# A change to a kernel

A Trainium2 kernel in raw Bass. Each change is traced through the code before it is run; then its result is given, and at the end why.

## The inputs

From the reference program:

~~~python
kernel_name = 'mk_flamingo_gated_d4_seqx_r8_059d29'
~~~

The reference program's inputs, by name, type and shape:

~~~text
x: float32 [16, 128, 128]
ctx_1024: float32 [16, 128, 128]
mask_BxS2_bk0: bool [16, 128]
mask_BxSxS2_ik1: int32 [16, 128, 128]
g_xattn: float32 [4]
g_ffn: float32 [4]
L0_xattn_wq: float32 [128, 128]
L0_xattn_wk: float32 [128, 128]
L0_xattn_wv: float32 [128, 128]
L0_xattn_wo: float32 [128, 128]
L0_ffn_router_w: float32 [8, 128]
L0_ffn_router_b: float32 [8]
L0_ffn_expert_w: float32 [8, 128, 128]
L0_ffn_expert_b: float32 [8, 128]
L1_xattn_Wq: float32 [1024, 128]
L1_xattn_Wk: float32 [1024, 128]
L1_xattn_Wv: float32 [1024, 128]
L1_xattn_Wu: float32 [128, 1024]
L1_xattn_bu: float32 [128]
L1_xattn_qn_w: float32 [64]
L1_xattn_qn_b: float32 [64]
L1_xattn_kn_w: float32 [64]
L1_xattn_kn_b: float32 [64]
L1_ffn_Wr: float32 [128, 8]
L1_ffn_br: float32 [8]
L1_ffn_W_up: float32 [4, 128, 341]
L1_ffn_b_up: float32 [4, 341]
L1_ffn_W_down: float32 [8, 341, 128]
L1_ffn_b_down: float32 [8, 128]
L2_xattn_Wq: float32 [128, 1024]
L2_xattn_Wkv: float32 [128, 2048]
L2_xattn_Wout: float32 [1024, 128]
L2_xattn_b_out: float32 [128]
L2_ffn_gate_w1: float32 [128, 128]
L2_ffn_gate_b1: float32 [128]
L2_ffn_gate_w2: float32 [8, 128]
L2_ffn_gate_b2: float32 [8]
L2_ffn_W1: float32 [512, 128]
L2_ffn_b1: float32 [512]
L2_ffn_W2: float32 [128, 512]
L2_ffn_b2: float32 [128]
L2_ffn_TW1: float32 [8, 512, 128]
L2_ffn_Tb1: float32 [8, 512]
L2_ffn_TW2: float32 [8, 128, 512]
L2_ffn_Tb2: float32 [8, 128]
L3_xattn_gamma: float32 [128]
L3_xattn_beta: float32 [128]
L3_ffn_Wq: float32 [128, 128]
L3_ffn_Wk: float32 [128, 128]
L3_ffn_Wv: float32 [128, 128]
L3_ffn_Wo: float32 [128, 128]
L3_ffn_bo: float32 [128]
L3_ffn_Wr: float32 [128, 8]
L3_ffn_We1: float32 [8, 128, 512]
L3_ffn_be1: float32 [8, 512]
L3_ffn_We2: float32 [8, 512, 128]
L3_ffn_be2: float32 [8, 128]
L3_ffn_ln1_g: float32 [128]
L3_ffn_ln1_b: float32 [128]
L3_ffn_ln2_g: float32 [128]
L3_ffn_ln2_b: float32 [128]
~~~

## The kernel

This version passes the check below. Parts that the changes do not touch are left out, as marked.

~~~python
from contextlib import ExitStack
import numpy as np
import concourse.bass as bass
from concourse import mybir
F32 = mybir.dt.float32
I32 = mybir.dt.int32
U32 = mybir.dt.uint32
U8 = mybir.dt.uint8
BF16 = mybir.dt.bfloat16
ALU = mybir.AluOpType
ACT = mybir.ActivationFunctionType
AX = mybir.AxisListType
B, S, D = 16, 128, 128
H = 16
E = 8
# ... lines 16 to 19 left out
def await_count(engine, semaphore, count):
    engine.wait_ge(semaphore, count)
    if not isinstance(count, int):
        engine.nop(nofuse=True)
class Item:
    def __init__(self, turn, offset, unroll, total):
        self.turn, self.offset, self.unroll = turn, offset, unroll
        self.number = turn * unroll + offset
        self.alive = not isinstance(turn, int) or 0 <= self.number < total
# ... lines 29 to 31 left out
        self.total = total
    def reached(self):
        return min(self.number + 1, self.total) if isinstance(self.turn, int) else self.number + 1
    def batches(self, size):
        count = self.turn * (self.unroll // size) + (self.offset + 1) // size
        return max(0, min(count, self.total // size)) if isinstance(self.turn, int) else count
    def slot(self, buffers):
        return self.offset % buffers
    def part(self, parts):
        return self.turn * (self.unroll // parts) + self.offset // parts, self.offset % parts
    def older_than(self, k):
        return not isinstance(self.turn, int) or self.number >= k
def sweep(engine, total, unroll, depth, body):
    head = min(-(-(depth + max(2, unroll)) // unroll) * unroll, total)
    def step(turn, phase):
        body(lambda lag: Item(turn, phase - lag, unroll, total))
    for n in range(head):
        step(n // unroll, n % unroll)
    if total > head:
        with engine.Fori(head // unroll, total // unroll) as turn:
            for phase in range(unroll):
                step(turn, phase)
    for n in range(total, total + depth):
        step(n // unroll, n % unroll)
def col(tensor, index, width=128):
    if isinstance(index, int):
        return tensor[:, index * width:(index + 1) * width]
    return tensor[:, bass.ds(index * width, width)]
class Norm:
    def __init__(self, nc, ctx, name, shared, eps=EPS):
# ... lines 62 to 80 left out
    def rstd(self, act, item):
        n, v = item.number, self.stats[:, item.slot(2), 7:8]
        await_count(act, self.spread, n + 1)
        act.activation(v, v, ACT.Ln, bias=self.k.eps5[:, 0:1]).then_inc(self.logged, 1)
        await_count(act, self.logged, n + 1)
        act.activation(v, v, ACT.Exp, scale=-0.5).then_inc(self.rstd_ready, 1)
    def normalise(self, dve, item):
# ... lines 88 to 91 left out
        dve.tensor_scalar(self.xn[:, p, :], col(self.k.X, n), self.stats[:, p, 6:7],
                          self.stats[:, p, 7:8], ALU.subtract, ALU.mult).then_inc(self.normed, 1)
    def transpose(self, pe, item, out):
        await_count(pe, self.normed, item.number + 1)
        pe.transpose(out, self.xn[:, item.slot(2), :], self.k.ident[:, :]).then_inc(self.turned, 1)
    def keep(self, dve, item, out):
        await_count(dve, self.turned, item.number + 1)
        dve.tensor_scalar(col(self.k.XNT, item.number), out, 1.0, None, ALU.mult).then_inc(self.kept, 1)
def stage_input_norm(nc, k):
    with ExitStack() as ctx:
# ... lines 102 to 105 left out
        block = ctx.enter_context(nc.Block(no_gpsimd_drain=True))
        @block.vector
        def _(dve):
            def normalise(q):
# ... lines 110 to 115 left out
            for q in range(4):
                dve.wait_ge(k.loaded[f"x{q}"], 16)
# ... lines 118 to 121 left out
            dve.wait_ge(k.loaded["consts"], 16)
        @block.scalar
        def _(act):
            act.preload_act_table_set(LOG_EXP)
            act.wait_ge(k.consts_ready, 2)
            for q in range(4):
                v = moments[:, 4 * q:4 * q + 4, 1]
                act.wait_ge(spread, q + 1)
                act.activation(v, v, ACT.Ln, bias=k.eps5[:, 0:1]).then_inc(logged, 1)
                act.wait_ge(logged, q + 1)
                act.activation(v, v, ACT.Exp, scale=-0.5).then_inc(rstd, 1)
            act.wait_ge(k.loaded["gates"], 16)
            act.activation(k.tg[:, :], k.gates[:, :], ACT.Tanh)
def stage_correlation(nc, k):
    with ExitStack() as ctx:
        sem = lambda what: nc.alloc_semaphore(f"cor_{what}")
        sb = lambda what, shape, dt=F32: ctx.enter_context(nc.sbuf_tensor(f"cor_{what}", shape, dt))
# ... lines 139 to 142 left out
        mx, ix = sb("mx", [128, 2, 8]), sb("ix", [128, 2, 8], U32)
# ... lines 144 to 148 left out
        with nc.Block(no_gpsimd_drain=True) as block:
            @block.gpsimd
            def _(pool):
                pool.wait_ge(k.loaded["ctx"], 16)
                def body(at):
# ... lines 154 to 157 left out
                    pool.tensor_copy(xa[:, p, :], col(k.XN, n)).then_inc(copied, 1)
                    pool.tensor_copy(ca[:, p, :], col(k.ctx, n)).then_inc(copied, 1)
                sweep(pool, B, 2, 0, body)
            @block.tensor
            def _(pe):
                pe.wait_ge(k.loaded["dft"], 16)
                pe.wait_ge(k.loaded["w0"], 16)
# ... lines 165 to 198 left out
            def _(act):
                def body(at):
                    b = at(0)
                    if b.alive:
# ... lines 203 to 206 left out
                        act.activation(fqk[:, p, :], k.ps[p][:, :], ACT.Copy).then_inc(spectra_kept, 1)
# ... lines 208 to 247 left out
        w, lag = sb("w", [128, N]), sb("lag", [128, N], I32)
        lagf, tot, hot = sb("lagf", [128, N]), sb("tot", [128, B]), sb("hot", [128, N, 8])
        hot2 = sb("hot2", [128, N, 8])
        rows = sb("rows", [128, B * 8])
# ... lines 252 to 284 left out
        v_done, v_kept, g_done, g_kept = sem("v_done"), sem("v_kept"), sem("g_done"), sem("g_kept")
# ... lines 286 to 374 left out
        last = dve.bn_aggr(moments[:, b, :], stats[:, b, :])
    return last
def router_logits(nc, k, name, weight, bias, expert_bias):
    with ExitStack() as ctx:
# ... lines 379 to 387 left out
        def _(pool):
            pool.wait_ge(k.loaded["small"], 16)
# ... lines 390 to 395 left out
        def _(dve):
            dve.wait_ge(done, B)
            source = k.ps[0][:, 0:B * E].rearrange("p (b e) -> p b e", e=E)
# ... lines 399 to 402 left out
def router_softmax(nc, k, name):
    with ExitStack() as ctx:
        top = ctx.enter_context(nc.sbuf_tensor(f"{name}_top", [128, B], F32))
        chain, shifted, exped = (nc.alloc_semaphore(f"{name}_{what}")
                                 for what in ("chain", "shifted", "exped"))
        block = ctx.enter_context(nc.Block(no_gpsimd_drain=True))
        wide = top[:, :].unsqueeze(2).to_broadcast([128, B, E])
        @block.vector
        def _(dve):
            dve.tensor_reduce(top[:, :], k.logits[:, :, :], AX.X, ALU.max).then_inc(chain, 1)
            dve.wait_ge(chain, 1)
            dve.tensor_tensor(k.logits[:, :, :], k.logits[:, :, :], wide, ALU.subtract).then_inc(shifted, 1)
# ... lines 415 to 424 left out
def gate_biases(nc, k, name):
    with ExitStack() as ctx:
        turned, kept, done = (nc.alloc_semaphore(f"{name}_gates_{what}") for what in ("turned", "kept", "done"))
        block = ctx.enter_context(nc.Block(no_gpsimd_drain=True))
        @block.tensor
        def _(pe):
            pe.transpose(k.ps[0][:, 0:128], k.gate[:, :, :].rearrange("p b e -> p (b e)"), k.ident).then_inc(turned, 1)
# ... lines 432 to 437 left out
        def _(act):
            act.wait_ge(turned, 1)
            act.activation(k.gateT[:, :], k.ps[0][:, 0:128], ACT.Copy).then_inc(kept, 1)
# ... lines 441 to 479 left out
def add_experts_0(nc, k, moments):
    with ExitStack() as ctx:
        sem = lambda what: nc.alloc_semaphore(f"e0_{what}")
        xs = ctx.enter_context(nc.sbuf_tensor("e0_xs", [128, 2, 2, D], F32))
# ... lines 484 to 487 left out
        means, meaned = ctx.enter_context(nc.sbuf_tensor("e0_means", [128, 2 * H], F32)), sem("meaned")
        block = ctx.enter_context(nc.Block(no_gpsimd_drain=True))
        PAIRS = B // 2
        @block.gpsimd
        def _(pool):
            def body(at):
# ... lines 494 to 497 left out
                pool.tensor_copy(xs[:, p, :, :].rearrange("p a d -> p (a d)"),
                                 col(k.XNT, n, 256)).then_inc(staged, 1)
            sweep(pool, PAIRS, 2, 0, body)
        @block.tensor
        def _(pe):
            pe.wait_ge(k.loaded["w1"], 16)
            def body(at):
# ... lines 505 to 507 left out
                for half in range(2):
                    for a in range(2):
                        if i.older_than(1):
                            await_count(pe, summed, 16 * n - 16 + 8 * half + 7 + a)
# ... lines 512 to 518 left out
        def _(dve):
            def body(at):
                i = at(0)
                n = i.number
                for e in range(E):
                    for a in range(2):
# ... lines 525 to 528 left out
                        total = col(k.XN, 2 * n + a)
# ... lines 530 to 542 left out
def gate_column(k, batch, expert):
    flat = k.gate[:, :, :].rearrange("p b e -> p (b e)")
    if isinstance(batch, int):
        return flat[:, batch * E + expert:batch * E + expert + 1]
    return flat[:, bass.ds(batch * E + expert, 1)]
def stage_head_attention(nc, k, name, wq, wk, wv, wo, bias_row, gate, qk_norm=None, key_mask=None):
# ... lines 549 to 568 stand in the diff
        qk_projected, squared, ssq_ready = sem("qk_projected"), sem("squared"), sem("ssq_ready")
        qk_logged, qk_rstd, qk_normed = sem("qk_logged"), sem("qk_rstd"), sem("qk_normed")
        qk_turned, qk_kept = sem("qk_turned"), sem("qk_kept")
        scored, maxed, subtracted, exped = sem("scored"), sem("maxed"), sem("subtracted"), sem("exped")
        p_turned, p_kept = sem("p_turned"), sem("p_kept")
        v_projected, v_kept, weighted = sem("v_projected"), sem("v_kept"), sem("weighted")
        inverted, o_normed, o_turned, o_kept = sem("inverted"), sem("o_normed"), sem("o_turned"), sem("o_kept")
        y_done = sem("y_done")
        norm = Norm(nc, ctx, name, k)
        score_bank, turn_bank = [k.ps[0], k.ps[1]], [k.ps[2], k.ps[3]]
        value_bank, project_bank, qkt_bank, out_bank = k.ps[4], k.ps[5], k.ps[6], k.ps[7]
# ... lines 580 to 586 stand in the diff
                n, p = b.number, b.slot(2)
                if b.older_than(2):
                    await_count(pool, qk_projected, 4 * n - 4)
                pool.tensor_copy(xs[:, p, :], col(k.XNT, n)).then_inc(staged, 1)
                pool.tensor_copy(cs[:, p, :], col(k.ctxT, n)).then_inc(staged, 1)
                if b.older_than(2):
                    await_count(pool, v_projected, 4 * n - 4)
                pool.tensor_copy(cv[:, p, :], col(k.ctxT, n)).then_inc(v_staged, 1)
            sweep(pool, B, 2, 0, body)
        @block.tensor
        def _(pe):
            for w in (name, "bias"):
                pe.wait_ge(k.loaded[w], 16)
            def await_out_bank(at, in_slot=()):
                j = at(lag["turn_o"] + ("turn_o" not in in_slot))
                if not j.before_first:
                    await_count(pe, o_kept, j.reached())
                outputs = at(lag["out"] + ("out" not in in_slot)).batches(4)
                if not isinstance(outputs, int) or outputs > 0:
                    await_count(pe, norm.updated, outputs)
                turned = at(lag["turn_x"] + 1).batches(4)
                if not isinstance(turned, int) or turned > 0:
                    await_count(pe, norm.kept, turned)
# ... lines 610 to 621 stand in the diff
                await_count(pe, qk_normed, i.number + 1)
                if i.older_than(1):
                    await_count(pe, qk_kept, i.number)
                j = at(lag["project_v"])
                if not j.before_first:
                    await_count(pe, v_kept, j.reached())
                for j in range(4):
                    last = pe.transpose(qkt_bank[:, j * 128:(j + 1) * 128],
# ... lines 630 to 657 stand in the diff
                await_count(pe, o_kept, i.number + 1)
                y = out_bank[:, 256:384]
                pe.matmul(y, k.ones[0:1, :], bias_row, start=True, stop=False)
                for j in range(8):
# ... lines 662 to 664 left out
            def project_v(i, at):
# ... lines 666 to 670 left out
                if i.older_than(1):
                    await_count(pe, v_kept, m)
                pe.matmul(qkt_bank[:, 0:256], cv[:, p, :], wv[:, g * 256:(g + 1) * 256], start=True,
                          stop=True).then_inc(v_projected, 1)
            def turn_p(i):
# ... lines 676 to 683 left out
            def project_qk(i):
                m, (b, g), p = i.number, i.part(4), (i.offset // 4) % 2
                await_count(pe, staged, 2 * b + 2)
                if i.older_than(1):
                    await_count(pe, qk_normed if qk_norm is not None else qk_kept, m)
                source, weight = (xs, wq) if g < 2 else (cs, wk)
                half = g % 2
                if qk_norm is not None:
                    last = pe.matmul(project_bank[:, :], source[:, p, :],
                                     weight[:, half * 512:(half + 1) * 512], start=True, stop=True)
                else:
                    for j in range(4):
                        at_pair = (half * 4 + j) * 128
                        last = pe.matmul(project_bank[:, j * 128:(j + 1) * 128],
                                         weight[:, at_pair:at_pair + 128], source[:, p, :],
# ... lines 699 to 705 stand in the diff
                if at(lag["values"]).alive:
                    values(at(lag["values"]))
                if at(lag["project_v"]).alive:
                    project_v(at(lag["project_v"]), at)
                if at(lag["out"]).ends_batch:
                    output(at(lag["out"]), at)
                if at(lag["turn_p"]).alive:
                    turn_p(at(lag["turn_p"]))
                if at(lag["turn_x"]).ends_batch:
                    await_out_bank(at, ("turn_o", "out"))
                    norm.transpose(pe, batch_of(at(lag["turn_x"])), out_bank[:, 384:512])
                if at(0).alive:
                    project_qk(at(0))
                if qk_norm is not None and at(lag["turn_qk"]).alive:
                    turn_qk(at(lag["turn_qk"]), at)
            sweep(pe, G, 8, depth, body)
        @block.scalar
        def _(act):
            act.preload_act_table_set(LOG_EXP)
            def square(i):
                await_count(act, qk_projected, i.number + 1)
                if i.older_than(1):
                    await_count(act, ssq_ready, i.number)
                act.activation(sq[:, :], project_bank[:, :], ACT.Square).then_inc(squared, 1)
            def keep_o(i):
                m, (b, g), p = i.number, i.part(4), (i.offset // 4) % 2
                await_count(act, o_turned, m + 1)
                if g == 0 and i.older_than(8):
                    await_count(act, y_done, b - 1)
                act.activation(oT[:, p, g * 256:(g + 1) * 256], out_bank[:, 0:256],
                               ACT.Copy).then_inc(o_kept, 1)
            def log_variance(i):
                v = ssq[:, i.slot(2), :]
                await_count(act, ssq_ready, i.number + 1)
                act.activation(v, v, ACT.Ln, bias=k.eps5[:, 0:1], scale=1.0 / W).then_inc(qk_logged, 1)
            def keep_qk(i):
                m, (b, g), p = i.number, i.part(4), (i.offset // 4) % 2
                await_count(act, qk_turned if qk_norm is not None else qk_projected, m + 1)
# ... lines 744 to 764 stand in the diff
                await_count(act, qk_logged, i.number + 1)
                act.activation(v, v, ACT.Exp, scale=-0.5).then_inc(qk_rstd, 1)
            def keep_p(i):
                m, p = i.number, i.slot(2)
                await_count(act, p_turned, m + 1)
                if i.older_than(2):
                    await_count(act, weighted, m - 1)
                act.activation(pT[:, p, :], turn_bank[p][:, :], ACT.Copy).then_inc(p_kept, 1)
            def keep_v(i):
                m, (b, g), p = i.number, i.part(4), (i.offset // 4) % 2
# ... lines 775 to 780 stand in the diff
            def exponentials(i):
                m, p = i.number, i.slot(2)
                await_count(act, subtracted, m + 1)
                if i.older_than(2):
                    await_count(act, p_turned, m - 1)
                act.activation(probs[:, p, :], shifted[:, p, :], ACT.Exp, scale=W ** -0.5).then_inc(exped, 1)
            def body(at):
                if at(lag["normalise"]).ends_batch:
# ... lines 789 to 793 left out
                if at(lag["keep_qk"]).alive:
                    keep_qk(at(lag["keep_qk"]))
                if qk_norm is not None and at(lag["square"]).alive:
                    log_variance(at(lag["square"]))
                if qk_norm is not None and at(lag["square"]).alive:
                    rstd_qk(at(lag["square"]))
                if at(lag["turn_o"]).alive:
                    keep_o(at(lag["turn_o"]))
                if at(lag["project_v"]).alive:
                    keep_v(at(lag["project_v"]))
                if at(lag["keep_p"]).alive:
                    keep_p(at(lag["keep_p"]))
            sweep(act, G, 8, depth, body)
        @block.vector
        def _(dve):
            def head_sums(i):
                await_count(dve, squared, i.number + 1)
                if i.older_than(2):
                    await_count(dve, qk_normed, i.number - 1)
                dve.tensor_reduce(ssq[:, i.slot(2), :], sq[:, :].rearrange("p (h w) -> p h w", w=W), AX.X,
                                  ALU.add).then_inc(ssq_ready, 1)
            o = value_bank[:, 0:4 * (W + 1)].rearrange("p (h w) -> p h w", h=4)
            def invert_sums(i):
                m, p = i.number, i.slot(2)
                await_count(dve, weighted, m + 1)
                dve.reciprocal(rec[:, p, :], o[:, :, W:W + 1].rearrange("p h w -> p (h w)")).then_inc(inverted, 1)
# ... lines 820 to 828 stand in the diff
                m, p = i.number, i.slot(2)
                await_count(dve, qk_rstd, m + 1)
                if i.older_than(2):
                    await_count(dve, qk_turned, m - 1)
                dve.tensor_tensor(qn[:, p, :].rearrange("p (h w) -> p h w", w=W),
                                  project_bank[:, :].rearrange("p (h w) -> p h w", w=W),
                                  ssq[:, p, :].unsqueeze(2).to_broadcast([128, 8, W]),
                                  ALU.mult).then_inc(qk_normed, 1)
            def maxima(i):
                await_count(dve, scored, i.number + 1)
                dve.tensor_reduce(mx[:, i.slot(2), :], score_bank[i.slot(2)][:, :].rearrange("p (h s) -> p h s", h=4),
                                  AX.X, ALU.max).then_inc(maxed, 1)
            def subtract(i):
# ... lines 842 to 845 left out
                dve.tensor_tensor(shifted[:, p, :].rearrange("p (h s) -> p h s", h=4),
                                  score_bank[p][:, :].rearrange("p (h s) -> p h s", h=4),
                                  mx[:, p, :].unsqueeze(2).to_broadcast([128, 4, S]),
                                  ALU.subtract).then_inc(subtracted, 1)
            def body(at):
# ... lines 851 to 858 left out
                if qk_norm is not None and at(lag["square"]).alive:
                    normalise_qk(at(lag["square"]))
                if at(lag["values"]).alive:
                    invert_sums(at(lag["values"]))
                if at(lag["out"]).ends_batch:
                    b = batch_of(at(lag["out"]))
                    await_count(dve, y_done, b.number + 1)
                    norm.update(dve, b, out_bank[:, 256:384], k.tg[:, gate:gate + 1])
                if at(lag["turn_x"]).ends_batch:
                    norm.keep(dve, batch_of(at(lag["turn_x"])), out_bank[:, 384:512])
                if at(lag["values"]).alive:
                    normalise_o(at(lag["values"]))
            sweep(dve, G, 8, depth, body)
def batch_of(item):
    return Item(item.turn, item.offset // 4, item.unroll // 4, B)
def centre_projections(act, k, halves, means, meaned):
    W, HEADS = 64, 2 * H
    head = lambda tensor, h: tensor[:, h * W:(h + 1) * W]
    act.wait_ge(k.loaded["a1"], 16)
    for h in range(HEADS):
        act.activation(head(halves, h), head(k.a1, h), ACT.Identity, scale=-1.0 / W,
                       accum_out=means[:, h:h + 1]).then_inc(meaned, 1)
    act.wait_ge(meaned, HEADS)
    for h in range(HEADS):
        act.activation(head(k.a1, h), head(k.a1, h), ACT.Identity, bias=means[:, h:h + 1])
def stage_attention_1(nc, k):
    stage_head_attention(nc, k, "a1", k.a1[:, 0:1024], k.a1[:, 1024:2048], k.a1[:, 2048:3072],
# ... lines 886 to 899 stand in the diff
    CAP = B * S // E
    BITS = 30
    STEP = 3
    ROUNDS, TRIED = BITS // STEP, 2 ** STEP - 1
    with ExitStack() as ctx:
        sem = lambda what: nc.alloc_semaphore(f"choice_{what}")
        sb = lambda what, shape, dt=F32: ctx.enter_context(nc.sbuf_tensor(f"choice_{what}", shape, dt))
        floor, cand = sb("floor", [128, E], I32), sb("cand", [128, TRIED + 1, E], I32)
        above = sb("above", [128, B, TRIED, E], BF16)
        ones_bf = sb("ones", [128, 128], BF16)
# ... lines 910 to 916 left out
        with nc.Block(no_gpsimd_drain=True) as block:
            @block.vector
            def _(dve):
                dve.wait_ge(k.loaded["bit_steps"], 16)
                dve.memset(floor[:, :], 0).then_inc(chain, 1)
                dve.memset(ones_bf[:, :], 1.0).then_inc(chain, 1)
# ... lines 923 to 976 left out
            def _(pe):
                pe.wait_ge(k.loaded["up1"], 16)
                for r in range(ROUNDS):
# ... lines 980 to 985 left out
                    for n in range(r * len(early) // ROUNDS, (r + 1) * len(early) // ROUNDS):
                        weights, source, _, target = early[n]
# ... lines 988 to 997 left out
            def _(act):
                for n, (_, _, bias, target) in enumerate(early):
                    act.wait_ge(early_done, n + 1)
                    act.activation(target, k.ps[4 + n % 4][0:target.shape[0], :], ACT.Silu,
                                   bias=bias).then_inc(early_kept, 1)
                act.wait_ge(early_kept, len(early))
def expert_quads(nc, k, name, groups, blocks, per_group, up, up_bias, down, function, finish_of, wait_for,
# ... lines 1005 to 1011 left out
    with ExitStack() as ctx:
# ... lines 1013 to 1017 left out
        block = ctx.enter_context(nc.Block(no_gpsimd_drain=True))
# ... lines 1019 to 1030 left out
        def _(pe):
            for w in wait_for:
                pe.wait_ge(k.loaded[w], 16)
            def body(at):
                i = at(0)
                if i.alive and not is_ready(i):
                    m, (q, g) = i.number, i.part(groups)
                    for f, rows in enumerate(blocks):
# ... lines 1039 to 1041 left out
                        bank = up_bank_of(i, f)
# ... lines 1043 to 1060 left out
        def _(act):
            def body(at):
                i = at(0)
                if i.alive and not is_ready(i):
                    m, (q, g), p = i.number, i.part(groups), i.slot(2)
                    for f, rows in enumerate(blocks):
# ... lines 1067 to 1069 left out
                        act.activation(hidden[0:rows, p, f, :], up_bank_of(i, f)[0:rows, :], function,
                                       bias=up_bias(g, f)).then_inc(hidden_ready, 1)
# ... lines 1072 to 1074 left out
        def _(dve):
            def body(at):
                i = at(1)
                if i.alive:
                    m, (q, g) = i.number, i.part(groups)
                    for j in range(4):
                        await_count(dve, down_done, m * 4 + j + 1)
                        total = col(k.XN, 4 * q + j)
# ... lines 1083 to 1094 left out
class UpdateFinish:
    depth = 0
# ... lines 1097 to 1123 left out
def stage_experts_1(nc, k):
# ... lines 1125 to 1130 left out
    with ExitStack() as ctx:
        moments = ctx.enter_context(nc.sbuf_tensor("e1_moments", [128, B, 2], F32))
        early = ctx.enter_context(nc.sbuf_tensor("e1_early", [128, 8, 3, 512], F32))
# ... lines 1134 to 1141 left out
def norm_pass(nc, k, name, moments):
    with ExitStack() as ctx:
        logged, rstd, normed, turned = (nc.alloc_semaphore(f"{name}_pass_{what}") for what in (
            "logged", "rstd", "normed", "turned"))
        block = ctx.enter_context(nc.Block(no_gpsimd_drain=True))
        bank = k.ps[0:4]
# ... lines 1148 to 1169 left out
def stage_modulated_mlp(nc, k):
    F, NM, J = 512, E + 1, 8
    R = NM * J
    CHUNKS = 2 * 16
    RING = 4
    with ExitStack() as ctx:
        sem = lambda what: nc.alloc_semaphore(f"mod_{what}")
        sb = lambda what, shape, dt=F32: ctx.enter_context(nc.sbuf_tensor(f"mod_{what}", shape, dt))
# ... lines 1178 to 1184 left out
        with nc.Block(no_gpsimd_drain=True) as block:
# ... lines 1186 to 1202 left out
            def _(act):
                for b in range(B):
# ... lines 1205 to 1208 left out
                    act.activation(h[:, 0:128], k.ps[q][:, (b % 4) * 128:(b % 4 + 1) * 128], ACT.Relu,
                                   bias=k.modw[:, 209:210], accum_out=hsum[:, b:b + 1]).then_inc(h_ready, 1)
                act.wait_ge(g_done, 1)
                act.activation(gates[:, :], k.ps[4][0:NM, 0:B], ACT.Identity, scale=1.0 / S,
                               bias=k.modw[0:NM, 210:211]).then_inc(g_kept, 1)
                act.activation(gate_rows[:, :], k.ps[4][0:R, B:2 * B], ACT.Identity, scale=1.0 / S,
                               bias=k.modw[0:R, 211:212]).then_inc(g_kept, 1)
# ... lines 1216 to 1231 left out
        loaded = [sem(f"loaded{i}") for i in range(RING)]
# ... lines 1233 to 1262 left out
        w1, w2 = homes
# ... lines 1264 to 1267 left out
        with nc.Block(no_gpsimd_drain=True) as block:
# ... lines 1269 to 1292 left out
            def _(act):
                def body(at):
# ... lines 1295 to 1299 left out
                    for f in range(4):
                        c = f * B + n
                        bias = column_bias[:, c:c + 1] if isinstance(c, int) else column_bias[:, bass.ds(c, 1)]
# ... lines 1303 to 1325 left out
def stage_masked_attention(nc, k):
    NEG = -9e15
    with ExitStack() as ctx:
        sem = lambda what: nc.alloc_semaphore(f"single_{what}")
        sb = lambda what, shape, dt=F32: ctx.enter_context(nc.sbuf_tensor(f"single_{what}", shape, dt))
        hidden_key, open_key, fill = sb("hidden_key", [128, 512]), sb("open_key", [128, 2, 512]), sb("fill", [128, 2, 512])
        logits, probs, pT = sb("logits", [128, 2, 512]), sb("probs", [128, 2, 512]), sb("pT", [128, 2, 512])
        mx, rec = sb("mx", [128, 2, 4]), sb("rec", [128, 2, 4])
# ... lines 1334 to 1337 left out
        scored, chain, shifted, exped = sem("scored"), sem("chain"), sem("shifted"), sem("exped")
# ... lines 1339 to 1469 left out
def stage_block_attention(nc, k):
    G, W = B * 4, 8
    PROJECT, KEEP_QKV, BLOCKS, SCORE, EXP, TURN_P, VALUES, NORM_O, TURN_O, OUT, ADD, NORMALISE, KEEP, TURN_OUT = \
        0, 1, 4, 3, 5, 5, 6, 6, 7, 7, 7, 8, 9, 10
    with ExitStack() as ctx:
        sem = lambda what: nc.alloc_semaphore(f"blk_{what}")
        sb = lambda what, shape, dt=F32: ctx.enter_context(nc.sbuf_tensor(f"blk_{what}", shape, dt))
        xs, qT, kT = sb("xs", [128, 2, D]), sb("qT", [128, 2, S]), sb("kT", [128, 2, S])
        kD, va = sb("kD", [128, 2, H, S]), sb("va", [128, 2, H, W + 1])
        shifted, probs, pT = sb("shifted", [128, 2, 512]), sb("probs", [128, 2, 512]), sb("pT", [128, 2, 512])
        mx, rec = sb("mx", [128, 2, 4]), sb("rec", [128, H])
        on, oT = sb("on", [128, D]), sb("oT", [128, D])
        r1, stats, out = sb("r1", [128, D]), sb("stats", [128, 8]), sb("out", [128, 2, D])
        staged, cleared = sem("staged"), sem("cleared")
        projected, qkv_kept, k_spread = sem("projected"), sem("qkv_kept"), sem("k_spread")
        scored, maxed, subtracted, exped = sem("scored"), sem("maxed"), sem("subtracted"), sem("exped")
        p_turned, p_kept, weighted, inverted = sem("p_turned"), sem("p_kept"), sem("weighted"), sem("inverted")
        o_normed, o_turned, o_kept, y_done = sem("o_normed"), sem("o_turned"), sem("o_kept"), sem("y_done")
        added, summed, spread, logged, rstd = (sem(w) for w in ("added", "summed", "spread", "logged", "rstd"))
        chain, out_ready, out_turned, out_kept = sem("chain"), sem("out_ready"), sem("out_turned"), sem("out_kept")
        score_bank, turn_bank, value_bank = k.ps[0:2], k.ps[2:4], k.ps[4:6]
# ... lines 1491 to 1628 left out
        def _(dve):
            def body(at):
                i = at(SCORE)
                if i.alive:
                    m, p = i.number, i.slot(2)
                    bank = score_bank[p][:, :].rearrange("p (h s) -> p h s", h=4)
# ... lines 1635 to 1687 left out
def choose_two(nc, k):
    with ExitStack() as ctx:
        sb = lambda what, shape: ctx.enter_context(nc.sbuf_tensor(f"two_{what}", shape, F32))
# ... lines 1691 to 1693 left out
        chain, shifted, exped = (nc.alloc_semaphore(f"two_{w}") for w in ("chain", "shifted", "exped"))
        block = ctx.enter_context(nc.Block(no_gpsimd_drain=True))
        wide = [128, B, E]
        @block.vector
        def _(dve):
# ... lines 1699 to 1715 left out
            dve.tensor_tensor(weight[:, 1, :], best[:, 1, :], best[:, 0, :], ALU.subtract).then_inc(shifted, 1)
# ... lines 1717 to 1727 left out
class SumFinish:
    depth = 0
# ... lines 1730 to 1738 left out
    def vector(self, dve, batch, bank, added, per_quad):
# ... lines 1740 to 1743 left out
        total = col(self.k.XN, n)
        await_count(dve, added, q * per_quad + per_quad)
        dve.tensor_tensor(total, total, col(self.k.out1, n), ALU.add).then_inc(self.joined, 1)
# ... lines 1747 to 1749 left out
        dve.bn_stats(self.stats[:, 0:6], total).then_inc(self.summed, 1)
# ... lines 1751 to 1755 left out
def stage_experts_3(nc, k):
# ... lines 1757 to 1761 left out
    with ExitStack() as ctx:
# ... lines 1763 to 1769 left out
        shrunk = ctx.enter_context(nc.sbuf_tensor("last_shrunk", [128, B, 1], F32))
        chain, logged, rstd, shifts, normed, scaled, base = (nc.alloc_semaphore(f"final_{w}") for w in (
            "chain", "logged", "rstd", "shifts", "normed", "scaled", "base"))
        stored = nc.alloc_semaphore("stored")
        ready = nc.alloc_semaphore("output_ready")
        with nc.Block(no_gpsimd_drain=True) as block:
            @block.scalar
            def _(act):
                act.preload_act_table_set(LOG_EXP)
                v = moments[:, :, 1]
                act.activation(v, v, ACT.Ln, bias=k.eps5[:, 1:2]).then_inc(logged, 1)
                act.wait_ge(logged, 1)
                act.activation(v, v, ACT.Exp, scale=-0.5).then_inc(rstd, 1)
                act.wait_ge(shifts, 1)
                for b in range(B):
                    act.activation(col(k.XN, b), col(k.XN, b), ACT.Identity, scale=moments[:, b, 1:2],
                                   bias=shrunk[:, b, 0:1]).then_inc(normed, 1)
            @block.vector
            def _(dve):
                dve.wait_ge(k.loaded["affine3"], 16)
# ... lines 1790 to 1802 left out
                for q in range(4):
# ... lines 1804 to 1808 left out
                    dve.tensor_tensor(four(k.X, q), four(k.X, q), four(k.XN, q), ALU.add).then_inc(ready, 1)
            @block.sync
            def _(sp):
                for q in range(4):
                    sp.wait_ge(ready, q + 1)
                    sp.dma_start(k.out[:, q * 512:(q + 1) * 512], k.X[:, q * 512:(q + 1) * 512]).then_inc(stored, 16)
                sp.wait_ge(stored, 64)
class Shared:
    pass
def flamingo_layers(nc, dram, out):
    k = Shared()
    with ExitStack() as ctx:
        def sb(name, shape, dt=F32):
            return ctx.enter_context(nc.sbuf_tensor(name, shape, dt))
        def sem(name):
            return nc.alloc_semaphore(name)
        k.ps = [ctx.enter_context(nc.psum_tensor(f"bank{i}", [128, BANK], F32)) for i in range(8)]
        k.X, k.XN, k.XNT = sb("X", [128, B * D]), sb("XN", [128, B * D]), sb("XNT", [128, B * D])
        ctx_both = sb("ctx_both", [128, 2 * B * D])
        k.ctx, k.ctxT = ctx_both[:, 0:B * D], ctx_both[:, B * D:2 * B * D]
        consts = sb("consts", [128, dram["consts"].shape[1]])
        k.ident, k.hmask, k.iota8, k.cmod = consts[:, 0:128], consts[:, 128:144], consts[:, 144:152], consts[:, 152:153]
        k.ones, k.before, k.jmask = consts[:, 153:281], consts[:, 281:409], consts[:, 409:417]
# ... lines 1832 to 1835 left out
        k.w1 = sb("w1", [128, 1024])
        k.attention_weights = sb("attention_weights", [128, 2 * 4096])
        k.a1, k.a2 = k.attention_weights[:, 0:4096], k.attention_weights[:, 4096:8192]
        k.bias, k.small = sb("bias", [1, 256]), sb("small", [128, dram["small"].shape[1]])
# ... lines 1840 to 1846 left out
        k.mod_weights = dram["mod_weights"]
        k.w3, k.bias3 = sb("w3", [128, 512]), sb("bias3", [1, 128])
        affine3, k.small3 = sb("affine3", [128, 6 * D]), sb("small3", [128, 168])
        k.affine3 = lambda n: affine3[:, n * D:(n + 1) * D]
# ... lines 1851 to 1862 stand in the diff
        with nc.Block(no_gpsimd_drain=True) as block:
            @block.sync
            def _(sp):
                for q in range(4):
                    sp.dma_start(k.X[:, q * 512:(q + 1) * 512],
# ... lines 1868 to 1873 stand in the diff
                nc.all_engine_barrier()
                nc.clear_and_free_semaphores(nc.allocated_since(free))
                nc.all_engine_barrier()
# ... lines 1877 to 1879 left out
LOADS = ["x0", "x1", "x2", "x3", "gates", "consts", "ctx", "dft", "w0", "small", "w1", "bias", "a1", "a2", "mask_bk0", "up1", "down1", "bit_steps", "modw", "modr",
# ... lines 1881 to 1885 left out
def layouts(v):
# ... lines 1887 to 1903 left out
    w1 = np.concatenate([v["L2_ffn_TW1"], v["L2_ffn_W1"][None]])
# ... lines 1905 to 1959 left out
~~~

## The check

Each version is built for the chip and then run in the instruction-level simulator with its race detector on. The run must end, and the outputs must be finite and agree with the reference within bounds. A version can fail by a data race, a semaphore race, a deadlock, NaN or inf, wrong values, a read of memory that it has not written, or a refusal by the build. The simulator fills memory that was never written with NaN and refuses most reads of bytes that still belong to an earlier tile.

## Change 1, to the kernel above

~~~diff
--- before.py
+++ after.py
@@ -549,20 +549,20 @@
     W = 64
     G = B * 4
     if qk_norm is not None:
-        lag = {"square": 1, "turn_qk": 1, "keep_qk": 2, "scores": 5, "project_v": 5, "subtract": 6, "exponentials": 7,
+        lag = {"square": 1, "turn_qk": 1, "keep_qk": 2, "scores": 5, "project_v": 5, "subtract": 5, "exponentials": 6,
                "turn_p": 7, "keep_p": 7, "values": 9, "turn_o": 11, "out": 11, "normalise": 12, "turn_x": 12}
     else:
-        lag = {"keep_qk": 1, "scores": 4, "project_v": 4, "subtract": 5, "exponentials": 7,
-               "turn_p": 7, "keep_p": 8, "values": 9, "turn_o": 11, "out": 11, "normalise": 12, "turn_x": 12}
+        lag = {"keep_qk": 1, "scores": 4, "project_v": 4, "subtract": 4, "exponentials": 5,
+               "turn_p": 6, "keep_p": 7, "values": 8, "turn_o": 10, "out": 10, "normalise": 11, "turn_x": 11}
     depth = max(lag.values())
     with ExitStack() as ctx:
         sem = lambda what: nc.alloc_semaphore(f"{name}_{what}")
         sb = lambda what, shape, dt=F32: ctx.enter_context(nc.sbuf_tensor(f"{name}_{what}", shape, dt))
         xs, cs, cv = sb("xs", [128, 2, D]), sb("cs", [128, 2, D]), sb("cv", [128, 2, D])
-        qT, kD = sb("qT", [128, 2, 8 * 128]), sb("kD", [128, 2, 8, 2, 128])
+        qT, kT = sb("qT", [128, 2, 8 * 128]), sb("kT", [128, 2, 8 * 128])
         va, oT = sb("va", [128, 2, H, W + 1]), sb("oT", [128, 2, 8 * 128])
         shifted, probs, pT = sb("shifted", [128, 2, 512]), sb("probs", [128, 2, 512]), sb("pT", [128, 2, 512])
-        mx, rec, on = sb("mx", [128, 2, 4]), sb("rec", [128, 2, 4]), sb("on", [128, 2, 256])
+        mx, rec, on = sb("mx", [128, 2, 4]), sb("rec", [128, 2, 4]), sb("on", [128, 2, 4, 2, W])
         if qk_norm is not None:
             sq, ssq, qn = sb("sq", [128, 512]), sb("ssq", [128, 2, 8]), sb("qn", [128, 2, 512])
         staged, v_staged, cleared = sem("staged"), sem("v_staged"), sem("cleared")
@@ -580,7 +580,6 @@
         block = ctx.enter_context(nc.Block(no_gpsimd_drain=True))
         @block.gpsimd
         def _(pool):
-            pool.memset(kD[:, :, :, :, :], 0.0).then_inc(cleared, 1)
             pool.memset(va[:, :, :, W:W + 1], 1.0).then_inc(cleared, 1)
             def body(at):
                 b = at(0)
@@ -610,12 +609,12 @@
             def values(i):
                 m, (b, g), p = i.number, i.part(4), (i.offset // 4) % 2
                 await_count(pe, p_kept, m + 1)
-                await_count(pe, v_kept, m + 1)
+                await_count(pe, v_kept, m + 2 - g % 2)
                 if i.older_than(1):
                     await_count(pe, o_normed, m)
                 for j in range(4):
                     last = pe.matmul(value_bank[:, j * (W + 1):(j + 1) * (W + 1)],
-                                     pT[:, i.slot(2), j * 128:(j + 1) * 128], va[:, p, 4 * g + j, :],
+                                     pT[:, i.slot(2), j * 128:(j + 1) * 128], va[:, p, g // 2 * 8 + 2 * j + g % 2, :],
                                      start=True, stop=True)
                 last.then_inc(weighted, 1)
             def turn_qk(i, at):
@@ -630,28 +629,32 @@
                                         qn[:, i.slot(2), j * 128:(j + 1) * 128], k.ident)
                 last.then_inc(qk_turned, 1)
             def turn_o(i, at):
-                await_count(pe, o_normed, i.number + 1)
+                await_count(pe, o_normed, i.number + 2 - i.offset % 2)
                 await_out_bank(at)
                 for j in range(2):
                     last = pe.transpose(out_bank[:, j * 128:(j + 1) * 128],
-                                        on[:, i.slot(2), j * 128:(j + 1) * 128], k.ident)
+                                        on[:, i.offset // 2 % 2, 2 * (i.offset % 2) + j, :, :].rearrange("p a w -> p (a w)"),
+                                        k.ident)
                 last.then_inc(o_turned, 1)
             def scores(i):
                 m, (b, g), p = i.number, i.part(4), (i.offset // 4) % 2
                 await_count(pe, qk_kept, 4 * b + (3 if g < 2 else 4))
                 if i.older_than(2):
-                    await_count(pe, subtracted, m - 1)
-                bank = score_bank[i.slot(2)]
+                    await_count(pe, subtracted, m)
+                halves = (slice(0, 64), slice(64, 128))
                 if key_mask is not None:
-                    pe.matmul(bank[:, :].rearrange("p (h s) -> p h s", h=4), k.ones_bf[0:1, :],
-                              col(key_mask, b).unsqueeze(1).to_broadcast([1, 4, S]),
-                              start=True, stop=False)
-                for j in range(2):
-                    pair = 2 * g + j
-                    last = pe.matmul(bank[:, j * 256:(j + 1) * 256], qT[:, p, pair * 128:(pair + 1) * 128],
-                                     kD[:, p, pair, :, :].rearrange("p a s -> p (a s)"),
-                                     start=key_mask is None, stop=key_mask is None or j == 1)
-                last.then_inc(scored, 1)
+                    for a in range(2):
+                        pe.matmul(score_bank[a][:, :].rearrange("p (h s) -> p h s", h=4), k.ones_bf[halves[a], :],
+                                  col(key_mask[halves[a], :], b).unsqueeze(1).to_broadcast([64, 4, S]),
+                                  start=True, stop=False)
+                for j in range(4):
+                    at_pair = (2 * g + j) * 128
+                    for a in range(2):
+                        last = pe.matmul(score_bank[a][:, j * 128:(j + 1) * 128], qT[halves[a], p, at_pair:at_pair + 128],
+                                         kT[halves[a], p, at_pair:at_pair + 128],
+                                         start=key_mask is None, stop=key_mask is None or j == 3)
+                        if j == 3:
+                            last.then_inc(scored, 1)
             def output(i, at):
                 p = (i.offset // 4) % 2
                 await_out_bank(at, ("turn_o",))
@@ -699,7 +702,7 @@
                                          start=True, stop=True)
                 last.then_inc(qk_projected, 1)
             def body(at):
-                if at(lag["scores"]).alive:
+                if at(lag["scores"]).alive and at(lag["scores"]).offset % 2 == 0:
                     scores(at(lag["scores"]))
                 if at(lag["turn_o"]).alive:
                     turn_o(at(lag["turn_o"]), at)
@@ -744,21 +747,13 @@
                 bank = qkt_bank if qk_norm is not None else project_bank
                 if g == 0 and i.older_than(8):
                     await_count(act, scored, 4 * b - 4)
-                half = (g % 2) * 4
-                if g < 2:
-                    parts = [(slice(0, 128), qT[:, p, half * 128:(half + 4) * 128], bank[:, :], 0)]
+                target = (qT if g < 2 else kT)[:, p, (g % 2) * 512:(g % 2) * 512 + 512]
+                c = 0 if g < 2 else 2
+                if qk_norm is not None:
+                    last = act.activation(target, bank[:, :], ACT.Identity, scale=qk_norm[:, c:c + 1],
+                                          bias=qk_norm[:, c + 1:c + 2])
                 else:
-                    parts = [(slice(64 * a, 64 * a + 64), kD[64 * a:64 * a + 64, p, half:half + 4, a, :],
-                              bank[64 * a:64 * a + 64, :].rearrange("p (j s) -> p j s", j=4), 2)
-                             for a in range(2)]
-                    if isinstance(i.number, int) and i.number < 4:
-                        act.wait_ge(cleared, 2)
-                for rows, target, source, c in parts:
-                    if qk_norm is not None:
-                        last = act.activation(target, source, ACT.Identity, scale=qk_norm[rows, c:c + 1],
-                                              bias=qk_norm[rows, c + 1:c + 2])
-                    else:
-                        last = act.activation(target, source, ACT.Copy)
+                    last = act.activation(target, bank[:, :], ACT.Copy)
                 last.then_inc(qk_kept, 1)
             def rstd_qk(i):
                 v = ssq[:, i.slot(2), :]
@@ -775,6 +770,8 @@
                 await_count(act, v_projected, m + 1)
                 if g == 0 and i.older_than(8):
                     await_count(act, weighted, 4 * b - 4)
+                if isinstance(m, int) and m < 4:
+                    act.wait_ge(cleared, 1)
                 act.activation(va[:, p, 4 * g:4 * g + 4, 0:W],
                                qkt_bank[:, 0:256].rearrange("p (h w) -> p h w", h=4),
                                ACT.Copy).then_inc(v_kept, 1)
@@ -820,9 +817,9 @@
             def normalise_o(i):
                 m, p = i.number, i.slot(2)
                 await_count(dve, inverted, m + 1)
-                if i.older_than(2):
-                    await_count(dve, o_turned, m - 1)
-                dve.tensor_tensor(on[:, p, :].rearrange("p (h w) -> p h w", h=4), o[:, :, 0:W],
+                if i.older_than(4):
+                    await_count(dve, o_turned, m - 2 - i.offset % 2)
+                dve.tensor_tensor(on[:, i.offset // 2 % 2, :, i.offset % 2, :], o[:, :, 0:W],
                                   rec[:, p, :].unsqueeze(2).to_broadcast([128, 4, W]),
                                   ALU.mult).then_inc(o_normed, 1)
             def normalise_qk(i):
@@ -886,14 +883,18 @@
                          k.a1[:, 3072:4096], k.bias[0:1, 0:128], 1, qk_norm=k.qk_affine)
 def stage_attention_2(nc, k):
     with ExitStack() as ctx:
-        mask_row = ctx.enter_context(nc.sbuf_tensor("mask_row", [1, B * S], BF16))
+        mask_row = ctx.enter_context(nc.sbuf_tensor("mask_row", [128, B * S], BF16))
         ready = nc.alloc_semaphore("mask_row_ready")
         with nc.Block(no_gpsimd_drain=True) as block:
             @block.vector
             def _(dve):
-                dve.wait_ge(k.loaded["mask_bk0"], 16)
-                dve.tensor_scalar(mask_row[:, :], k.mask_bk0[0:1, :], -1e30, None, ALU.mult).then_inc(ready, 1)
-                dve.memset(k.ones_bf[:, :], 1.0).then_inc(ready, 1)
+                dve.wait_ge(k.loaded["mask_bk0"], 32)
+                dve.memset(mask_row[:, :], 0.0).then_inc(ready, 1)
+                dve.memset(k.ones_bf[:, :], 1.0)
+                dve.wait_ge(ready, 1)
+                for row in (0, 64):
+                    dve.tensor_scalar(mask_row[row:row + 1, :], k.mask_bk0[row:row + 1, :], -1e30, None,
+                                      ALU.mult).then_inc(ready, 1)
         stage_head_attention(nc, k, "a2", k.a2[:, 0:1024], k.a2[:, 1024:2048], k.a2[:, 2048:3072],
                              k.a2[:, 3072:4096], k.bias[0:1, 128:256], 2, key_mask=mask_row)
 def choose_tokens(nc, k, early):
@@ -1851,12 +1852,12 @@
         k.mask_ik1 = sb("mask_ik1", [128, B * S], I32)
         k.out1, k.out = k.ctx, out
         k.dram = dram
-        k.mask_bk0 = sb("mask_bk0", [1, B * S], U8)
-        k.ones_bf = sb("ones_bf", [1, 128], BF16)
+        k.mask_bk0 = sb("mask_bk0", [65, B * S], U8)
+        k.ones_bf = sb("ones_bf", [128, 128], BF16)
         k.loaded = {name: sem(f"loaded_{name}") for name in LOADS + LATE_LOADS}
         k.consts_ready = sem("consts_ready")
         targets = {"gates": k.gates, "consts": consts, "ctx": ctx_both, "dft": dft, "w0": k.w0,
-                   "w1": k.w1, "a1": k.a1, "a2": k.a2, "bias": k.bias, "small": k.small, "mask_bk0": k.mask_bk0,
+                   "w1": k.w1, "a1": k.a1, "a2": k.a2, "bias": k.bias, "small": k.small, "mask_bk0": k.mask_bk0[0:1, :],
                    "up1": k.up1, "down1": k.down1, "bit_steps": steps,
                    "modw": k.modw, "modr": k.modr,
                    "w3": k.w3, "bias3": k.bias3, "affine3": affine3, "small3": k.small3, "mask_ik1": k.mask_ik1}
@@ -1868,6 +1869,7 @@
                                  dram["x"][:, q * 512:(q + 1) * 512]).then_inc(k.loaded[f"x{q}"], 16)
                 for name in LOADS[4:]:
                     sp.dma_start(targets[name][:, :], dram[name]).then_inc(k.loaded[name], 16)
+                sp.dma_start(k.mask_bk0[64:65, :], dram["mask_bk0"]).then_inc(k.loaded["mask_bk0"], 16)
         for first, last in SEMAPHORE_GROUPS:
             group = STAGES[first:last]
             if first:
~~~

### Trace

1. The hunks, in order.
 - Lags. With qk_norm: `subtract` 6→5, `exponentials` 7→6. Without it: subtract 4, exponentials 5, turn_p 6, keep_p 7, values 8, turn_o/out 10, normalise/turn_x 11.
 - Buffers: `kD` becomes `kT` [128,2,1024]; `on` becomes [128,2,4,2,64].
 - Pool: the `kD` memset goes, so `cleared` totals 1.
 - PE: new `v_kept` count and `va` index in `values`; new `o_normed` count and `on` slice in `turn_o`; `scores` computes two groups per call, with K=64 halves into banks 0 and 1.
 - PE body: `scores` runs at even offsets only.
 - ACT: `keep_qk` is one full-height write; `keep_v` takes over the `cleared` wait.
 - DVE: `normalise_o` has a new `o_turned` count and output slice.
 - Mask: `mask_row` and `ones_bf` grow to 128 rows, `mask_bk0` to 65; a second DMA fills row 64; the wait becomes 32.

2. Head numbering. A call at even g uses pairs `2*g + j`, j=0..3, and half a. At g=2, a=1, j=3 that is pair 7, head 15. Bank a serves group g+a. In `values`, `g // 2 * 8 + 2 * j + g % 2` at g=3, j=3 is 8+6+1=15. At g=0 it gives heads 0, 2, 4, 6, which are half 0 of pairs 0..3. The two agree.

3. Is V present for the spread heads? `keep_v` of group g writes heads 4g..4g+3. Group 0 needs heads 0..6, so V groups 0 and 1: `m + 2 - g % 2` = 2. Group 1 needs heads 1..7: 1+2-1=2. Group 63 waits for 64, the total. With qk_norm, project_v of m+1 runs at step m+6 and values of m at m+9; without it, m+5 and m+8. Neither wait looks forward.

4. Does `scores` overwrite an unread bank? At m=2 it waits `subtracted` ≥ 2, so groups 0 and 1 have left banks 0 and 1. At m=62 it waits 62. The producer, subtract of m-1, is at DVE step m+4 with qk_norm; scores of m is at PE step m+5. The K side: at g=0 `qk_kept` ≥ 4b+3 covers both q halves and the first k half; at g=2, 4b+4 covers the rest. Group 4b+2 is kept at ACT step 4b+4 (norm) or 4b+3 (no norm), one step before the score call. Buffer reuse: `await_count(act, scored, 4 * b - 4)` still means all groups of batch b-2, since each call increments `scored` twice and 32 calls give 64.

5. Do the two row tiles collide in PSUM? The Trainium skill's PSUM page warns that different row tiles may not write one bank at the same time. Rows 0..63 write only `score_bank[0]` and rows 64..127 only `score_bank[1]`, the mask matmuls included. Each operand pair has the same halves, starting at partitions 0 or 64, which the TensorE page permits as tile rows. Could `scored` m+1 be met by the a=1 increment first? That page states that MATMULs complete in program order, and a=0 j=3 is issued before a=1 j=3. Closed.

6. Accumulation with the mask. In each bank, one `start=True` matmul writes all 512 columns, then four `start=False` matmuls add 128 columns each; no other start touches that bank in between. Without the mask every matmul starts, which clears only bits, and no column is added to again. Sound.

7. Does the mask give the same sum over 64 rows? `mask_row` is zeroed, then rows 0 and 64 receive mask × -1e30. `ones_bf` is 1.0 on all rows. Each half therefore sums one real row and 63 zero rows. Ordering on DVE: memset increments `ready` to 1, `dve.wait_ge(ready, 1)`, then the row writes. Nothing else can have raised `ready` by then. Partition 64 is a quadrant start, and each tensor_scalar has one tensor input.
 `ones_bf` has no increment. Its reader is in the next block, and the passing code hands over `k.tg` and the last centred `k.a1` writes without an increment too; this rests on the block boundary, whose lowering is not printed.

8. Is `mask_bk0` row 64 written before the read? `sp.dma_start(k.mask_bk0[64:65, :], dram["mask_bk0"])` adds 16 to the same semaphore. The DMA page warns that two DMAs in flight on one semaphore make partial counts meaningless, but 32 is the full total, so both have landed. Rows 1..63 are never read in the printed lines. No other printed wait names this semaphore; some stages are left out.

9. `on` through the loop. Groups 0 and 1 fill slot 0, groups 2 and 3 slot 1, group 4 returns to slot 0. `turn_o` of group 0 reads j=0,1 with both a, and waits `o_normed` ≥ 2; group 1 reads j=2,3 and also waits 2. Group 1 is normalised at DVE step 10 (norm) and turn_o of group 0 is at step 11; without norm, 9 and 10. Overwrite: group 4 waits `o_turned` ≥ 2, both readers of slot 0. Group 5 waits 5-2-1=2, correct. Group 63 waits 60, so groups 58 and 59 are done, as slot 63//2%2=1 needs. Negative offsets in the loop keep their parity modulo 8: offset -11 gives -6%2=0, and number 8t-11 at t=2 is 5, slot 0. The transposed columns are pair 2g+j, matching `oT[:, p, g * 256:...]`.

10. Who waits for the ones column of `va`? The old wait for `cleared` ≥ 2 in `keep_qk` is gone, together with one memset. `keep_v` waits 1 for m<4, before the `v_kept` increment that `values` waits for. The head is 24 steps, so those m are integers. `kT` needs no clearing: `keep_qk` writes all 128 rows and 512 columns per half. The affine columns 0/1 and 2/3 are as before.

11. Can shortened lags close a cycle? With norm, at step s: subtract(s-5) needs scores from step s or s-1; exponentials(s-6) needs subtract at s-1; turn_p(s-7) needs exponentials at s-1; keep_p(s-7) needs turn_p at s, issued before `project_qk`; values(s-9) needs keep_p at s-2. Without norm: 4, 5, 6, 7, 8, each one step apart. The back waits reach older steps: keep_p's `weighted` at m-1 is met by values in step s or s-1. turn_o, out and turn_x keep their mutual distances, so `await_out_bank` counts hold.
 One point stays open: `maxima` is called in lines left out, and `subtract` now shares the lag of `scores`. Were `subtract` placed first in that body, its presumed wait on `maxed` would block its own queue. The call order is not printed.

12. Weighing. SBUF shrinks by 8192 bytes per partition for `kT`; `on` keeps its 2048 bytes. No printed line yields a wrong count, head or unwritten byte. The riskiest new access is the paired write into both score banks, closed by `await_count(pe, subtracted, m)` with one bank per row tile. The leftover risk is the unseen DVE call order, which would be a hang. The forecast is that the version passes.

Verdict before the run: it passes the check (chance of passing: 83 in 100).

### Result

The version was refused by the build.

~~~text
AssertionError: matmul with a register-addressed operand needs every operand at partition 0; lhsT starts at partition 64
  line 53, in sweep: step(turn, phase)
  line 47, in step: body(lambda lag: Item(turn, phase - lag, unroll, total))
  line 706, in body: scores(at(lag["scores"]))
  line 647, in scores: pe.matmul(score_bank[a][:, :].rearrange("p (h s) -> p h s", h=4), k.ones_bf[halves[a], :],
~~~

## Trying a fix

The build refuses a matmul whose lhsT starts at partition 64 while one of its operands is register-addressed. The traceback reaches the mask matmul in `scores` through the `step` call inside `Fori`. There `b` depends on the loop register, so `col(key_mask[halves[a], :], b)` takes `bass.ds`. At a=1, `k.ones_bf[halves[a], :]` starts at partition 64. The change's split of this matmul into halves set it off. The pair matmuls also use partition 64, but `p`, `g` and `at_pair` come from static offsets.

One repair has the mask operands at partition 0 without a row tile beside rows 64..127 in bank 1. Full-height operands give both. Both banks then sum rows 0 and 64, so each row must carry half of -1e30.

~~~diff
--- before.py
+++ after.py
@@ -645,6 +645,6 @@
                 if key_mask is not None:
                     for a in range(2):
-                        pe.matmul(score_bank[a][:, :].rearrange("p (h s) -> p h s", h=4), k.ones_bf[halves[a], :],
-                                  col(key_mask[halves[a], :], b).unsqueeze(1).to_broadcast([64, 4, S]),
+                        pe.matmul(score_bank[a][:, :].rearrange("p (h s) -> p h s", h=4), k.ones_bf[:, :],
+                                  col(key_mask, b).unsqueeze(1).to_broadcast([128, 4, S]),
                                   start=True, stop=False)
                 for j in range(4):
@@ -894,5 +894,5 @@
                 dve.wait_ge(ready, 1)
                 for row in (0, 64):
-                    dve.tensor_scalar(mask_row[row:row + 1, :], k.mask_bk0[row:row + 1, :], -1e30, None,
+                    dve.tensor_scalar(mask_row[row:row + 1, :], k.mask_bk0[row:row + 1, :], -5e29, None,
                                       ALU.mult).then_inc(ready, 1)
         stage_head_attention(nc, k, "a2", k.a2[:, 0:1024], k.a2[:, 1024:2048], k.a2[:, 2048:3072],
~~~

Both operands of the register-addressed mask matmul now start at partition 0. The matmuls at partition 64 have static addresses. Two rows at -5e29 sum to the former bf16 mask value, and the other 126 rows are zero. No count or allocation changes. The new risk is a full-height matmul followed by a 64-row one in the same bank: they share array rows, which should keep them apart. The unprinted call order of `maxima` and `subtract` remains a smaller risk. Chance of passing: 82 in 100.

The patched version passed the check.

The run confirms that the register-addressed mask matmul builds at partition 0 and that the outputs stay within bounds; the patched version was not run on a chip. The patch cures the fault for the check. It gives up the half-height mask tiles and any overlap between them. "each row must carry half of -1e30" is too strong: row 0 at -1e30 with row 64 left zero gives the same sum.

## Why change 1 failed

The deciding rule, a common start at partition 0 as soon as one operand's address is held in a register, comes from the build's message. Before the change the mask matmul took `k.ones_bf[0:1, :]` and a one-row `key_mask`, which kept it legal in the rolled loop.

On a chip. The build refuses this version, so no program exists and nothing reaches a chip.

The trace in hindsight. Step 5 went wrong: "Each operand pair has the same halves, starting at partitions 0 or 64, which the TensorE page permits as tile rows." The page does permit those starts; the mistake was to take that as enough for a matmul with an operand addressed by a register. Step 6 treated the mask matmul only for accumulation, and step 7 only for its contents.

The printed code showed the new combination: `col` has a `bass.ds` branch for a non-integer index, and `sweep` passes the `Fori` variable as `turn`. In `scores` the mask matmul alone joined a register offset to a new start partition.

Step 11's open point on `maxima` and `subtract` did not materialise: the patched version keeps those lags and ran to the end. The head numbers of step 2 and the `on` waits of step 9 hold. Step 12 has a wrong size, which did not decide the result: "`on` keeps its 2048 bytes" is false, since [128, 2, 256] in F32 takes 2048 bytes per partition and [128, 2, 4, 2, 64] takes 4096. Its statement of the leftover risk also left out the refusal that came.

To carry over. When a change moves matmul operands to a partition other than 0, or makes the address of one operand depend on a loop register, check for each call inside a rolled loop whether any operand's offset depends on the loop register; this builder refuses that combination, while static operands at partition 64 are accepted.
